# A change to a kernel

A Trainium2 kernel in Tile for eight cores. Each change is traced through the code before it is run; then its result is given, and at the end why.

## The inputs

From the reference program:

~~~python
kernel_name = 'mk_decoder_postln_d1_seqx_r8_dc769d'
~~~

The reference program's inputs, by name, type and shape, before any split over the cores:

~~~text
x: bfloat16 [2, 512, 128]
ctx_1024: bfloat16 [2, 32, 128]
L0_attn_ln1_w: bfloat16 [128]
L0_attn_ln1_b: bfloat16 [128]
L0_attn_q_w: bfloat16 [128, 128]
L0_attn_q_b: bfloat16 [128]
L0_attn_k_w: bfloat16 [128, 128]
L0_attn_k_b: bfloat16 [128]
L0_attn_v_w: bfloat16 [128, 128]
L0_attn_v_b: bfloat16 [128]
L0_attn_o_w: bfloat16 [128, 128]
L0_attn_o_b: bfloat16 [128]
L0_attn_ln2_w: bfloat16 [128]
L0_attn_ln2_b: bfloat16 [128]
L0_attn_fc_w: bfloat16 [512, 128]
L0_attn_fc_b: bfloat16 [512]
L0_attn_proj_w: bfloat16 [128, 512]
L0_attn_proj_b: bfloat16 [128]
L0_xattn_Wq: bfloat16 [128, 128]
L0_xattn_bq: bfloat16 [128]
L0_xattn_Wk: bfloat16 [128, 128]
L0_xattn_bk: bfloat16 [128]
L0_xattn_Wv: bfloat16 [128, 128]
L0_xattn_bv: bfloat16 [128]
L0_ffn_w_g: bfloat16 [128, 8]
L0_ffn_c_fc: bfloat16 [8, 128, 512]
L0_ffn_c_proj: bfloat16 [8, 512, 128]
~~~

## The kernel

This version passes the check below.

~~~python
from contextlib import ExitStack
import numpy as np
import ml_dtypes
import concourse.bass as bass
from concourse import mybir
BF = mybir.dt.bfloat16
F32 = mybir.dt.float32
ALU = mybir.AluOpType
ACT = mybir.ActivationFunctionType
AX = mybir.AxisListType
EPS = 1e-5
CAP = 320.0
SCALE = float(1.0 / np.sqrt(128.0))
def input_shard_spec():
    return {
        "x": ("core_a", ("core_b", "hbm"), None),
        "ctx_1024": ("core_a", None, None),
    }
FILL = (11, 3, 1, 5, 0, 0, 0, 0, 0, 0, 0, 0, 5, 8, 5, 6, 1, 16, 5, 9, 4, 5, 0)
RFC, RO, RP, RBK, RBV, RVB, RONE = 0, 4, 5, 6, 7, 8, 32
def _consts():
    bf = ml_dtypes.bfloat16
    p = np.arange(128)
    h, d = p // 8, p % 8
    same_h = h[:, None] == h[None, :]
    picks = np.zeros((128, 2))
    picks[[RVB + 1, RONE], 0] = 1.0
    picks[[RVB + 2, RONE], 1] = 1.0
    first = np.concatenate([np.eye(128), d[:, None] == d[None, :], picks], axis=1)
    collect = np.stack([same_h & (d[None, :] == e) for e in range(8)], axis=1)
    token = 8 * (p % 16) + p // 16
    upper = token[:, None] < token[None, :]
    eight = np.broadcast_to(p[:, None] < 8, (128, 128))
    center = np.eye(128) - 1.0 / 128
    second = np.concatenate([same_h, collect.reshape(128, 1024), center, upper, eight], axis=1)
    before = np.zeros((8, 128, 128))
    for r in range(8):
        before[r, :r, :] = 1.0
    as_bf = lambda a: np.ascontiguousarray(a.astype(np.float32).astype(bf))
    return as_bf(first), as_bf(second), as_bf(before.reshape(1024, 128))
def kernel(tc, ins, outs):
    with tc.manual_schedule():
        _body(tc, ins, outs)
def _body(tc, ins, outs):
    nc = tc.nc
    out = outs[0]
    first_np, second_np, before_np = _consts()
    c_first = nc.inline_tensor(first_np, name="c_first")
    c_second = nc.inline_tensor(second_np, name="c_second")
    c_before = nc.inline_tensor(before_np, name="c_before")
    groups = [list(range(8))]
    with (
        tc.sbuf_pool(name="w", bufs=1) as W,
        tc.sbuf_pool(name="s", bufs=1) as S,
        tc.tile_pool(name="ps", bufs=1, space=bass.MemoryType.PSUM) as P,
        ExitStack() as stack,
    ):
        def psum(bank, shape, dt=F32, name=None):
            return P.tile(shape, dt, name=name or f"ps{bank}", tag=f"b{bank}")
        nc.scalar.preload_act_table_set("natural_log_exp_and_others")
        ones = W.tile([128, 128], BF, name="ones")
        nc.vector.memset(ones[:], 1.0)
        junk = [psum(0, [128, 512], name="junk")]
        fill = iter(FILL)
        def warm(width=128):
            for _ in range(next(fill)):
                nc.tensor.matmul(junk[0][:, 512 - width : 512], lhsT=ones[:], rhs=ones[:, 0:1].to_broadcast([128, width]), start=True, stop=True)
        def load(name, shape, src, eng=None, dt=BF):
            t = W.tile(shape, dt, name=name)
            (eng or nc.sync).dma_start(out=t[:], in_=src)
            return t
        qkvb, rows, rows2 = (W.tile([128, 128], BF, name=n) for n in ("qkvb", "rows", "rows2"))
        nc.vector.memset(qkvb[:], 0.0)
        nc.vector.memset(qkvb[RONE : RONE + 1, :], 1.0)
        nc.vector.memset(rows[:], 0.0)
        nc.vector.memset(rows2[:], 0.0)
        def row(tile, i, key):
            nc.sync.dma_start(out=tile[i : i + 1, :], in_=ins[key][None, :])
        col = lambda k: ins[k][:].rearrange("(p o) -> p o", o=1)
        x_sb = W.tile([128, 128], BF, name="x_sb")
        nc.sync.dma_start(out=x_sb[:], in_=ins["x"][0, :, :].rearrange("(a b) f -> b a f", b=8))
        wq = load("wq", [128, 128], ins["L0_attn_q_w"][:, :], nc.gpsimd)
        first = load("first", [128, 258], c_first[:, :])
        wv = load("wv", [128, 128], ins["L0_attn_v_w"][:, :])
        ln1 = W.tile([128, 2], BF, name="ln1")
        nc.gpsimd.dma_start(out=ln1[:, 0:1], in_=col("L0_attn_ln1_w"))
        wk = load("wk", [128, 128], ins["L0_attn_k_w"][:, :])
        nc.gpsimd.dma_start(out=ln1[:, 1:2], in_=col("L0_attn_ln1_b"))
        row(qkvb, RVB, "L0_attn_v_b")
        row(qkvb, RVB + 1, "L0_attn_k_b")
        row(qkvb, RVB + 2, "L0_attn_q_b")
        fcw = load("fcw", [128, 4, 128], ins["L0_attn_fc_w"].rearrange("(j f) c -> f j c", j=4))
        second = load("second", [128, 1536], c_second[:, :])
        wo = load("wo", [128, 128], ins["L0_attn_o_w"][:, :])
        prw = load("prw", [128, 4, 128], ins["L0_attn_proj_w"].rearrange("c (j f) -> c j f", j=4))
        row(rows, RO, "L0_attn_o_b")
        nc.sync.dma_start(out=rows[RFC : RFC + 4, :], in_=ins["L0_attn_fc_b"][:].rearrange("(j f) -> j f", j=4))
        ln2 = W.tile([128, 2], BF, name="ln2")
        nc.sync.dma_start(out=ln2[:, 0:1], in_=col("L0_attn_ln2_w"))
        nc.sync.dma_start(out=ln2[:, 1:2], in_=col("L0_attn_ln2_b"))
        row(rows, RP, "L0_attn_proj_b")
        cfc, cpr = [], []
        def load_cfc(i):
            cfc.append(load(f"cfc{i}", [128, 4, 512], ins["L0_ffn_c_fc"][4 * i : 4 * i + 4, :, :].rearrange("e d f -> d e f")))
        load_cfc(0)
        ctx = load("ctx", [32, 128], ins["ctx_1024"][0, :, :])
        xwq = load("xwq", [128, 128], ins["L0_xattn_Wq"][:, :])
        xwk = load("xwk", [128, 128], ins["L0_xattn_Wk"][:, :])
        row(rows2, RBK, "L0_xattn_bk")
        row(rows2, RBV, "L0_xattn_bv")
        bq = load("bq", [128, 1], col("L0_xattn_bq"))
        load_cfc(1)
        xwv = load("xwv", [128, 128], ins["L0_xattn_Wv"][:, :])
        wg = load("wg", [128, 8], ins["L0_ffn_w_g"][:, :])
        pid = nc.sync.partition_id()
        before = load("before", [128, 128], c_before[bass.ds(pid * 128, 128), :])
        for i in range(8):
            cpr.append(load(f"cpr{i}", [128, 4, 128], ins["L0_ffn_c_proj"][i, :, :].rearrange("(j f) c -> f j c", j=4)))
        ident, dmat = first[:, 0:128], first[:, 128:256]
        same_h = second[:, 0:128]
        collect = second[:, 128:1152].rearrange("p (e j) -> p e j", e=8)
        center, upper, eight = second[:, 1152:1280], second[:, 1280:1408], second[:, 1408:1536]
        st = W.tile([128, 9], F32, name="st")
        nc.vector.memset(st[:, 6:8], 0.0)
        nc.vector.memset(st[:, 8:9], 128.0 * EPS)
        mhalf = W.tile([128, 1], F32, name="mhalf")
        nc.vector.memset(mhalf[:], -0.5)
        pexp = W.tile([128, 128], BF, name="pexp")
        nc.vector.memset(pexp[:], 0.0)
        vx = W.tile([128, 128], BF, name="vx")
        nc.vector.memset(vx[:], 0.0)
        allc = W.tile([128, 16], BF, name="allc")
        nc.vector.memset(allc[:], 0.0)
        def pick(i, n=128):
            return ident[:, i : i + 1].to_broadcast([128, n])
        def pick1(i):
            return first[:, 256 + i : 257 + i].to_broadcast([128, 128])
        def mm(out, lhsT, rhs, start=False, stop=False, **kw):
            nc.tensor.matmul(out, lhsT=lhsT, rhs=rhs, start=start, stop=stop, **kw)
        def stats(src, name, on_pool=False):
            nc.vector.bn_stats(out=st[:, 0:6], in_=src)
            mv = S.tile([128, 2], F32, name=name + "_mv")
            nc.vector.bn_aggr(out=mv[:], in_=st[:])
            rs = S.tile([128, 1], F32, name=name + "_rs")
            if on_pool:
                nc.gpsimd.tensor_tensor(out=rs[:], in0=mv[:, 1:2], in1=mhalf[:], op=ALU.pow)
            else:
                ln = S.tile([128, 1], F32, name=name + "_ln")
                nc.scalar.activation(out=ln[:], in_=mv[:, 1:2], func=ACT.Ln)
                nc.scalar.activation(out=rs[:], in_=ln[:], func=ACT.Exp, scale=-0.5)
            return mv, rs
        def centered(src, mv, name):
            xc = S.tile([128, 128], F32, name=name)
            nc.vector.tensor_scalar(out=xc[:], in0=src, scalar1=mv[:, 0:1], scalar2=None, op0=ALU.subtract)
            return xc
        def scaled(xc, rs, name, dt=BF):
            o = S.tile([128, 128], dt, name=name)
            nc.vector.tensor_scalar(out=o[:], in0=xc[:], scalar1=rs[:, 0:1], scalar2=None, op0=ALU.mult)
            return o
        every = W.tile([128, 1024], BF, name="every")
        cc = stack.enter_context(tc.collective(replica_groups=groups, shared_outs=[allc[:], every[:]], sems=3))
        warm(256)
        warm()
        spread = W.tile([128, 8, 128], BF, name="spread")
        nc.gpsimd.tensor_copy(
            spread[:].rearrange("p e (h d) -> p e h d", d=8),
            ident.rearrange("p (h e o) -> p e h o", e=8, o=1).to_broadcast([128, 8, 16, 8]),
        )
        mv1, rs1 = stats(x_sb[:], "ln1")
        xc1 = centered(x_sb[:], mv1, "xc1")
        xn = scaled(xc1, rs1, "xn")
        wtp = psum(6, [128, 3, 128], BF)
        wT = W.tile([128, 3, 128], BF, name="wT")
        nc.tensor.transpose(wtp[:, 0, :], wv[:], ident)
        nc.tensor.transpose(wtp[:, 2, :], wq[:], ident)
        nc.tensor.transpose(wtp[:, 1, :], wk[:], ident)
        nc.scalar.copy(wT[:], wtp[:])
        warm()
        tp = psum(1, [128, 128], BF)
        nc.tensor.transpose(tp[:], xn[:], ident)
        xnT = S.tile([128, 128], BF, name="xnT")
        nc.vector.tensor_scalar(out=xnT[:], in0=tp[:], scalar1=ln1[:, 0:1], scalar2=ln1[:, 1:2], op0=ALU.mult, op1=ALU.add)
        v_ps, ka, kb, qa, qb = psum(2, [128, 128]), psum(3, [128, 128]), psum(6, [128, 128]), psum(7, [128, 128]), psum(1, [128, 128])
        warm()
        mm(v_ps[:], qkvb[:], pick(RVB), start=True)
        mm(v_ps[:], wT[:, 0, :], xnT[:], stop=True)
        def project(out, j, bias):
            mm(out[:], wT[:, j, :], xnT[:], start=True)
            mm(out[:], qkvb[:], bias, stop=True)
        project(ka, 1, pick(RVB + 1))
        project(kb, 1, pick1(0))
        vT = S.tile([128, 128], BF, name="vT")
        nc.vector.tensor_copy(vT[:], v_ps[:])
        vr = [psum(4, [128, 4, 128]), psum(5, [128, 4, 128])]
        warm()
        for e in range(4):
            mm(vr[0][:, e, :], spread[:, e, :], vT[:], start=True, stop=True)
        project(qa, 2, pick(RVB + 2))
        for e in range(4, 8):
            mm(vr[1][:, e - 4, :], spread[:, e, :], vT[:], start=True, stop=True)
        project(qb, 2, pick1(1))
        def feature(ya, yb, name):
            ex = S.tile([128, 128], F32, name=name + "_ex")
            nc.scalar.activation(out=ex[:], in_=ya[:], func=ACT.Exp)
            f = S.tile([128, 1, 128], BF, name=name)
            nc.vector.scalar_tensor_tensor(out=f[:, 0, :], in0=ex[:], scalar=1.0, in1=yb[:], op0=ALU.min, op1=ALU.max)
            return f
        def product(out, a, f, n):
            nc.vector.tensor_tensor(out=out, in0=a, in1=f[:].to_broadcast([128, n, 128]), op=ALU.mult)
        fk = feature(ka, kb, "fk")
        pr = S.tile([128, 8, 128], BF, name="pr")
        product(pr[:, 0:4, :], vr[0][:], fk, 4)
        ks = psum(2, [128, 128])
        warm()
        mm(ks[:], dmat, fk[:, 0, :], start=True, stop=True)
        fq = feature(qa, qb, "fq")
        vs = S.tile([128, 4, 128], BF, name="vs")
        nc.scalar.copy(vs[:], vr[1][:])
        kv0, kv1, kv2 = psum(3, [128, 4, 128]), psum(6, [128, 2, 128]), psum(7, [128, 2, 128])
        ftp = psum(0, [128, 4, 128], BF)
        for j in range(4):
            nc.tensor.transpose(ftp[:, j, :], fcw[:, j, :], ident)
        warm()
        mm(kv0[:], dmat, pr[:, 0:4, :], start=True, stop=True)
        product(pr[:, 4:8, :], vs[:], fk, 4)
        fcT = W.tile([128, 4, 128], BF, name="fcT")
        nc.scalar.copy(fcT[:], ftp[:])
        wtp2 = psum(4, [128, 2, 128], BF)
        nc.tensor.transpose(wtp2[:, 0, :], wo[:], ident)
        warm()
        mm(kv1[:], dmat, pr[:, 4:6, :], start=True, stop=True)
        mm(kv2[:], dmat, pr[:, 6:8, :], start=True, stop=True)
        rd = S.tile([128, 128], BF, name="rd")
        nc.vector.tensor_tensor(out=rd[:], in0=ks[:], in1=fq[:, 0, :], op=ALU.mult)
        kvs = S.tile([128, 2, 128], BF, name="kvs")
        nc.scalar.copy(kvs[:], kv1[:])
        rr = S.tile([128, 8, 128], BF, name="rr")
        product(rr[:, 0:4, :], kv0[:], fq, 4)
        den = psum(1, [128, 128])
        warm()
        mm(den[:], same_h, rd[:], start=True, stop=True)
        lden = S.tile([128, 128], F32, name="lden")
        nc.scalar.activation(out=lden[:], in_=den[:], func=ACT.Ln)
        rden = S.tile([128, 128], F32, name="rden")
        nc.scalar.activation(out=rden[:], in_=lden[:], func=ACT.Exp, scale=-1.0)
        product(rr[:, 6:8, :], kv2[:], fq, 2)
        product(rr[:, 4:6, :], kvs[:], fq, 2)
        woT = W.tile([128, 128], BF, name="woT")
        nc.scalar.copy(woT[:], wtp2[:, 0, :])
        ptp = psum(5, [128, 4, 128], BF)
        for j in range(4):
            nc.tensor.transpose(ptp[:, j, :], prw[:, j, :], ident)
        prT = W.tile([128, 4, 128], BF, name="prT")
        nc.scalar.copy(prT[:], ptp[:])
        at = psum(2, [128, 128])
        warm()
        for e in (0, 1, 2, 3):
            mm(at[:], collect[:, e, :], rr[:, e, :], start=(e == 0))
        x1, y1, y1T = psum(3, [128, 128]), psum(6, [128, 128]), psum(7, [128, 128])
        mm(x1[:], ident, x_sb[:], start=True)
        mm(x1[:], pick(RO), rows[:])
        warm()
        for e in (6, 7, 4, 5):
            mm(at[:], collect[:, e, :], rr[:, e, :], stop=(e == 5))
        for acc, l, r in ((y1, ident, x_sb[:]), (y1T, x_sb[:], ident)):
            mm(acc[:], l, r, start=True)
            mm(acc[:], l, r)
        atT = S.tile([128, 128], BF, name="atT")
        nc.vector.tensor_tensor(out=atT[:], in0=at[:], in1=rden[:], op=ALU.mult)
        hp = psum(1, [128, 4, 128])
        for j in range(4):
            mm(hp[:, j, :], rows[:], pick(RFC + j), start=(j == 0), skip_group_check=True)
        warm()
        mm(x1[:], atT[:], woT[:], stop=True)
        mm(y1[:], atT[:], woT[:])
        mm(y1T[:], woT[:], atT[:])
        mv2, rs2 = stats(x1[:], "ln2")
        nc.scalar.preload_act_table_set("gelu_and_others")
        xc2 = centered(x1[:], mv2, "xc2")
        for i in (RO, RP):
            mm(y1[:], pick(i), rows[:])
            mm(y1T[:], rows[:], pick(i))
        ctp = psum(4, [128, 32], BF)
        nc.tensor.transpose(ctp[:], ctx[:], ident[0:32, 0:32])
        ctxT = W.tile([128, 32], BF, name="ctxT")
        nc.vector.tensor_copy(ctxT[:], ctp[:])
        side = psum(5, [128, 512], name="side")
        mm(side[:, 0:128], xwq[:], center, start=True, stop=True)
        xn2 = scaled(xc2, rs2, "xn2")
        wqc = W.tile([128, 128], BF, name="wqc")
        nc.vector.tensor_copy(wqc[:], side[:, 0:128])
        junk[0] = psum(0, [128, 512], name="junk")
        warm()
        tp2 = psum(2, [128, 128], BF)
        nc.tensor.transpose(tp2[:], xn2[:], ident)
        xn2T = S.tile([128, 128], BF, name="xn2T")
        nc.vector.tensor_scalar(out=xn2T[:], in0=tp2[:], scalar1=ln2[:, 0:1], scalar2=ln2[:, 1:2], op0=ALU.mult, op1=ALU.add)
        warm()
        for j in range(4):
            mm(hp[:, j, :], fcT[:, j, :], xn2T[:], stop=(j == 3), skip_group_check=True)
        hT = S.tile([128, 4, 128], BF, name="hT")
        nc.scalar.activation(out=hT[:], in_=hp[:], func=ACT.Gelu)
        nc.scalar.preload_act_table_set("natural_log_exp_and_others")
        mm(side[:, 128:160], xwk[:], ctxT[:], start=True)
        mm(side[:, 128:160], rows2[:], pick(RBK, 32), stop=True)
        kT = W.tile([128, 32], BF, name="kT")
        nc.vector.tensor_copy(kT[:], side[:, 128:160])
        warm()
        mm(side[:, 160:192], wqc[:], kT[:], start=True, stop=True)
        mm(side[:, 192:224], bq[:].to_broadcast([128, 128]), kT[:], start=True, stop=True)
        gm = W.tile([128, 32], BF, name="gm")
        brep = W.tile([128, 32], F32, name="brep")
        nc.vector.tensor_scalar(out=gm[:], in0=side[:, 160:192], scalar1=SCALE, scalar2=None, op0=ALU.mult)
        nc.vector.tensor_scalar(out=brep[:], in0=side[:, 192:224], scalar1=SCALE, scalar2=None, op0=ALU.mult)
        warm()
        for j in range(4):
            mm(y1[:], hT[:, j, :], prT[:, j, :], stop=(j == 3))
        for j in range(4):
            mm(y1T[:], prT[:, j, :], hT[:, j, :], stop=(j == 3))
        mva, rsa = stats(y1[:], "lna", on_pool=True)
        y1Ts = S.tile([128, 128], BF, name="y1Ts")
        nc.vector.tensor_copy(y1Ts[:], y1T[:])
        mm(side[0:32, 224:352], ctxT[:], xwv[:], start=True)
        mm(side[0:32, 224:352], pick(RBV, 32), rows2[:], stop=True)
        mm(side[:, 352:360], ones[:], wg[:], start=True, stop=True)
        warm()
        sc = psum(2, [128, 32])
        mm(sc[:], y1Ts[:], gm[:], start=True, stop=True)
        nsg = W.tile([128, 8], F32, name="nsg")
        nc.scalar.copy(vx[0:32, :], side[0:32, 224:352])
        nc.scalar.mul(nsg[:], side[:, 352:360], -1.0)
        sb = S.tile([128, 32], F32, name="sb")
        nc.vector.scalar_tensor_tensor(out=sb[:], in0=sc[:], scalar=rsa[:, 0:1], in1=brep[:], op0=ALU.mult, op1=ALU.add)
        nmx = S.tile([128, 1], F32, name="nmx")
        nc.vector.tensor_reduce(out=nmx[:], in_=sb[:], axis=AX.X, op=ALU.max, negate=True)
        z = S.tile([128, 128], F32, name="z")
        nc.vector.tensor_scalar(out=z[:], in0=y1[:], scalar1=mva[:, 0:1], scalar2=rsa[:, 0:1], op0=ALU.subtract, op1=ALU.mult)
        ssum = S.tile([128, 1], F32, name="ssum")
        nc.scalar.activation(out=pexp[:, 0:32], in_=sb[:], func=ACT.Exp, bias=nmx[:], accum_out=ssum[:])
        rsum = S.tile([128, 1], F32, name="rsum")
        nc.vector.reciprocal(rsum[:], ssum[:])
        warm()
        tpb = psum(2, [128, 128], BF)
        nc.tensor.transpose(tpb[:], pexp[:], ident)
        pT = S.tile([128, 128], BF, name="pT")
        nc.vector.tensor_copy(pT[:], tpb[:])
        av = psum(4, [128, 128])
        warm()
        mm(av[:], pT[:], vx[:], start=True, stop=True)
        y2 = S.tile([128, 128], F32, name="y2")
        nc.vector.scalar_tensor_tensor(out=y2[:], in0=av[:], scalar=rsum[:, 0:1], in1=z[:], op0=ALU.mult, op1=ALU.add)
        y2b = S.tile([128, 128], BF, name="y2b")
        nc.scalar.copy(y2b[:], y2[:])
        mvb, rsb = stats(y2[:], "lnb")
        nc.scalar.preload_act_table_set("gelu_and_others")
        yc = centered(y2[:], mvb, "yc")
        warm()
        tpr = psum(7, [128, 128], BF)
        nc.tensor.transpose(tpr[:], y2b[:], ident)
        y2T = S.tile([128, 128], BF, name="y2T")
        nc.vector.tensor_copy(y2T[:], tpr[:])
        lg = psum(7, [128, 8])
        warm()
        mm(lg[:], y2T[:], wg[:], start=True, stop=True)
        ub = scaled(yc, rsb, "ub")
        lgs = S.tile([128, 1, 8], F32, name="lgs")
        nc.vector.scalar_tensor_tensor(out=lgs[:, 0, :], in0=nsg[:], scalar=mvb[:, 0:1], in1=lg[:], op0=ALU.mult, op1=ALU.add)
        tpu = psum(2, [128, 128], BF)
        warm()
        nc.tensor.transpose(tpu[:], ub[:], ident)
        m8 = S.tile([128, 8, 1], F32, name="m8")
        nc.vector.max(out=m8[:, :, 0], in_=lgs[:, 0, :])
        uT = S.tile([128, 128], BF, name="uT")
        nc.vector.tensor_copy(uT[:], tpu[:])
        msk = S.tile([128, 2, 8], BF, name="msk")
        nc.vector.tensor_tensor(out=msk[:], in0=lgs[:].to_broadcast([128, 2, 8]), in1=m8[:, 0:2, :].to_broadcast([128, 2, 8]), op=ALU.is_equal)
        mskf = msk[:].rearrange("p a b -> p (a b)")
        dl = S.tile([128, 1], F32, name="dl")
        nc.vector.tensor_scalar(out=dl[:], in0=m8[:, 0, :], scalar1=m8[:, 1, :], scalar2=rsb[:, 0:1], op0=ALU.subtract, op1=ALU.mult)
        th = S.tile([128, 1], F32, name="th")
        nc.scalar.activation(out=th[:], in_=dl[:], func=ACT.Tanh, scale=0.5)
        h2 = [None] * 8
        def up(e):
            t = psum((4, 5, 6)[e % 3], [128, 4, 128])
            for j in range(4):
                mm(t[:, j, :], cfc[e // 4][:, e % 4, 128 * j : 128 * j + 128], uT[:], start=True, stop=True)
            h2[e] = S.tile([128, 4, 128], BF, name=f"h2_{e}")
            nc.scalar.activation(out=h2[e][:], in_=t[:], func=ACT.Gelu)
        ye = [None] * 8
        def down(e):
            ye[e] = psum((1, 2, 7, 0)[e % 4], [128, 128])
            for j in range(4):
                mm(ye[e][:], h2[e][:, j, :], cpr[e][:, j, :], start=(j == 0), stop=(j == 3))
        warm()
        up(0)
        cnt = psum(7, [128, 16])
        mm(cnt[:], ones[:], mskf, start=True, stop=True)
        cnts = S.tile([1, 16], BF, name="cnts")
        nc.vector.tensor_copy(cnts[:], cnt[0:1, :])
        inc = cc.remote_dma_broadcast_einops(allc[0:8, :], cnts[:], remote_sem=cc.sems[0], repeat="R p f -> S (R p) f")
        cc.wait_inc(cc.sems[0], inc, acquire=[allc[:]])
        rk = psum(3, [128, 16])
        mm(rk[:], upper, mskf, start=True)
        up(1)
        u = scaled(yc, rsb, "u", F32)
        pp = S.tile([128, 2, 1], F32, name="pp")
        nc.vector.tensor_scalar(out=pp[:, 0, :], in0=th[:], scalar1=0.5, scalar2=0.5, op0=ALU.mult, op1=ALU.add)
        nc.vector.tensor_scalar(out=pp[:, 1, :], in0=th[:], scalar1=-0.5, scalar2=0.5, op0=ALU.mult, op1=ALU.add)
        wp = S.tile([128, 2, 8], F32, name="wp")
        nc.vector.tensor_tensor(out=wp[:], in0=msk[:], in1=pp[:].to_broadcast([128, 2, 8]), op=ALU.mult)
        acc = [u, None]
        def combine(e):
            nacc = S.tile([128, 128], F32, name=f"acc{e}")
            prev = acc[e % len(acc)]
            if prev is None:
                nc.vector.tensor_scalar(out=nacc[:], in0=ye[e][:], scalar1=we[:, e : e + 1], scalar2=None, op0=ALU.mult)
            else:
                nc.vector.scalar_tensor_tensor(out=nacc[:], in0=ye[e][:], scalar=we[:, e : e + 1], in1=prev[:], op0=ALU.mult, op1=ALU.add)
            acc[e % len(acc)] = nacc
        up(2)
        down(0)
        mm(rk[:], before[:], allc[:])
        mm(rk[:, 8:16], eight, allc[:, 0:8], stop=True)
        up(3)
        down(1)
        wkp = S.tile([128, 16], F32, name="wkp")
        nc.vector.scalar_tensor_tensor(out=wkp[:], in0=rk[:], scalar=CAP, in1=wp[:].rearrange("p a b -> p (a b)"), op0=ALU.is_lt, op1=ALU.mult)
        we = S.tile([128, 8], F32, name="we")
        nc.vector.tensor_tensor(out=we[:], in0=wkp[:, 0:8], in1=wkp[:, 8:16], op=ALU.add)
        up(4)
        down(2)
        up(5)
        combine(0)
        combine(1)
        down(3)
        up(6)
        combine(2)
        down(4)
        up(7)
        nc.scalar.preload_act_table_set("natural_log_exp_and_others")
        combine(3)
        down(5)
        combine(4)
        down(6)
        combine(5)
        both = S.tile([128, 128], F32, name="both")
        nc.vector.tensor_tensor(out=both[:], in0=acc[0][:], in1=acc[1][:], op=ALU.add)
        acc = [both]
        down(7)
        combine(6)
        combine(7)
        acc = acc[0]
        mvc, rsc = stats(acc[:], "lnc")
        ac = centered(acc[:], mvc, "ac")
        fin = scaled(ac, rsc, "fin")
        for h, eng in ((0, nc.sync), (1, nc.scalar)):
            half = every[:, 512 * h : 512 * h + 512]
            inc = cc.remote_dma_broadcast_einops(half, fin[64 * h : 64 * h + 64, :], remote_sem=cc.sems[1 + h], repeat="R (b a) f -> S (R a) (b f)", sizes=dict(b=4))
            cc.wait_inc(cc.sems[1 + h], inc, acquire=[half])
            eng.dma_start(out=out.rearrange("b (p k) c -> (b p) (k c)", k=8)[:, 512 * h : 512 * h + 512], in_=half)
~~~

## The check

Each version is built for the chip and then run in the instruction-level simulator with its race detector on. The run must end, and the outputs must be finite and agree with the reference within bounds. A version can fail by a data race, a semaphore race, a deadlock, NaN or inf, wrong values, a read of memory that it has not written, or a refusal by the build. The simulator fills memory that was never written with NaN and refuses most reads of bytes that still belong to an earlier tile. Tile gives a tile its slot at its first write; tiles of one tag take their slots in the order in which the code first writes them, while other ready work may be reordered; a deadlock over slots is found when the kernel is built.

## Change 1, to the kernel above

~~~diff
--- before.py
+++ after.py
@@ -28,8 +28,7 @@
     picks[[RVB + 2, RONE], 1] = 1.0
     first = np.concatenate([np.eye(128), d[:, None] == d[None, :], picks], axis=1)
     collect = np.stack([same_h & (d[None, :] == e) for e in range(8)], axis=1)
-    token = 8 * (p % 16) + p // 16
-    upper = token[:, None] < token[None, :]
+    upper = p[:, None] < p[None, :]
     eight = np.broadcast_to(p[:, None] < 8, (128, 128))
     center = np.eye(128) - 1.0 / 128
     second = np.concatenate([same_h, collect.reshape(128, 1024), center, upper, eight], axis=1)
@@ -77,8 +76,7 @@
         def row(tile, i, key):
             nc.sync.dma_start(out=tile[i : i + 1, :], in_=ins[key][None, :])
         col = lambda k: ins[k][:].rearrange("(p o) -> p o", o=1)
-        x_sb = W.tile([128, 128], BF, name="x_sb")
-        nc.sync.dma_start(out=x_sb[:], in_=ins["x"][0, :, :].rearrange("(a b) f -> b a f", b=8))
+        x_sb = load("x_sb", [128, 128], ins["x"][0, :, :])
         wq = load("wq", [128, 128], ins["L0_attn_q_w"][:, :], nc.gpsimd)
         first = load("first", [128, 258], c_first[:, :])
         wv = load("wv", [128, 128], ins["L0_attn_v_w"][:, :])
@@ -455,6 +453,7 @@
         fin = scaled(ac, rsc, "fin")
         for h, eng in ((0, nc.sync), (1, nc.scalar)):
             half = every[:, 512 * h : 512 * h + 512]
-            inc = cc.remote_dma_broadcast_einops(half, fin[64 * h : 64 * h + 64, :], remote_sem=cc.sems[1 + h], repeat="R (b a) f -> S (R a) (b f)", sizes=dict(b=4))
+            src = fin[:].rearrange("(a h b) f -> h a b f", h=2, b=4)[h]
+            inc = cc.remote_dma_broadcast_einops(half, src, remote_sem=cc.sems[1 + h], repeat="R a b f -> S (R a) (b f)")
             cc.wait_inc(cc.sems[1 + h], inc, acquire=[half])
             eng.dma_start(out=out.rearrange("b (p k) c -> (b p) (k c)", k=8)[:, 512 * h : 512 * h + 512], in_=half)
~~~

### Trace

1. The hunks in order.
   - `_consts`: `token` goes away and `upper` becomes `p[:, None] < p[None, :]`. It is still 128x128, in columns 1280:1408 of `second`.
   - `x_sb`: now `load("x_sb", [128, 128], ins["x"][0, :, :])`, on the sync queue, BF, pool `W`.
   - Tail: `src = fin[:].rearrange("(a h b) f -> h a b f", h=2, b=4)[h]` replaces `fin[64*h : 64*h+64, :]`, and the pattern becomes `R a b f -> S (R a) (b f)`. Semaphores `cc.sems[1]` and `cc.sems[2]`, `half` and the out DMA are kept.

2. Load. The old pattern `(a b) f -> b a f`, b=8, put token 8a+b on partition 16b+a: partition 0 token 0, partition 1 token 8, partition 17 token 9, partition 127 token 127. Now partition p holds token p. `load` allocates `W.tile(shape, dt, name=name)` and issues `nc.sync.dma_start`, so name, size, dtype, queue and queue position match the old lines. `ins["x"][0]` is 128 rows of 128 columns on this core, as `before` with 128-row blocks and the eight 16-row output groups imply. Size and writer are unchanged.

3. Does any consumer before the router know the old order? `stats`, `centered` and `scaled` work per partition. `transpose(tp, xn)` puts tokens on the free axis. `dmat`, `same_h`, `collect` and `spread` contract over feature partitions and keep the token column. `x1`, `y1` use `ident` with `x_sb` and give token rows; `y1T` uses `x_sb` as lhsT and gives token columns. `at * rden` matches column by column. `fcw`, `prw` and `wo` carry no token axis. Cross attention takes its scores per token over 32 context columns, and `pT` against `vx` contracts over context. All are equivariant under a token permutation, so the order is free there.

4. Router rank. `mm(rk, upper, mskf)` gives rk[j] = sum over i of upper[i, j] * mskf[i]. With partition equal to token, an earlier token is i < j, which is the new `upper`. Row 0 counts nothing, row 64 counts tokens 0..63, row 127 counts 0..126. Had only one of the two changed, ranks would be wrong; both changed. `before` and `eight` use core indices and totals from `cnt`, which sums all tokens. `allc[0:8]` and its wait are untouched. The values 0 and 1 are exact in bf16. This closes on the new `upper` line.

5. Output map. `out.rearrange("b (p k) c -> (b p) (k c)", k=8)` wants, on row 16R+a, columns 512h + 128b + f, token 8a+4h+b. The new `(a h b)` with h=2, b=4 leaves a=16, and partition is 8a+4h+b. For h=0: a=0 takes partitions 0..3, a=7 takes 56..59, a=15 takes 120..123. For h=1: 4..7, 60..63, 124..127. Each half has 64 rows of 256 bytes, and its destination is 16 partitions by 512 columns per sender. The shapes agree and token equals partition, so the logical map is right.

6. Is the new source operand legal? Its dims are [8 rows, 16], [1 row, 4], [1, 128]; the first two cannot merge. The Trainium skill (DMA: Bandwidth & Descriptors) warns that an SBUF-side DMA pattern whose non-leading dim steps whole partitions builds and runs but mis-addresses on the chip, with a shape-register destination exempt. If `src` went out as one raw operand, b=1 would read 256 bytes further along partition 8a, past `fin`. The old source was 64 adjacent partitions, so one traversal could keep the partition in dim 0. The old einops also decomposed `(b a)` and placed `b` in columns, so one side had to cross partitions in a later dim there too. How `remote_dma_broadcast_einops` splits its pattern is not printed. This risk stays open; the page describes the chip, and reports no build refusal.

7. Ordering. `fin` is written whole by `scaled` on VectorE before either broadcast. Both halves only read it, on disjoint partitions. `inc` comes from each call, and `wait_inc` is given that call's count. `acquire=[half]` precedes the `dma_start` of that half. The two halves of `every` are columns 0:512 and 512:1024, disjoint. No race is added.

8. Space and engines. No tile is added, constants keep their sizes, and PSUM tags are untouched. No compute engine receives the strided partition view.

9. Weighing. Load, rank mask and output map change together and agree. The riskiest access is the two-level partition source `src`. Logically it is closed by `(a h b)` against `(p k)`, k=8, while its physical lowering rests on the unseen helper. If it fails, wrong values from the mis-addressed source come first, or else a builder refusal. The forecast is a narrow pass.

Verdict before the run: it passes the check (chance of passing: 56 in 100).

### Result

The version was refused by the build.

~~~text
AssertionError: an SBUF operand that walks partition rows in a dim other than its first is built with AP.rearrange_multi_partition, not passed as a plain AP: AP(tensor=Tile(name='fin_680', shape=VecI64([128, 128]), dtype=dt.bfloat16, base_partition=0, manual_sbuf_range=None, manual_base_name=None, donated_from=None), offset=0, ap=[[1024, 16], [128, 4], [1, 128]], const_val=None, runtime_checks=(), dep_tracking_offset=None)
~~~

## Trying a fix

Step 6 isolates this operand: the message's `[[1024, 16], [128, 4], [1, 128]]` is `src` over `fin`, with rows of 128 elements. The builder refuses its second partition walk. The repair passes `fin[:]` plainly and leaves `(a k)` to einops, as `(b a)` was, avoiding strided selection.

~~~diff
--- before.py
+++ after.py
@@ -157,5 +157,5 @@
             return o
         every = W.tile([128, 1024], BF, name="every")
-        cc = stack.enter_context(tc.collective(replica_groups=groups, shared_outs=[allc[:], every[:]], sems=3))
+        cc = stack.enter_context(tc.collective(replica_groups=groups, shared_outs=[allc[:], every[:]], sems=2))
         warm(256)
         warm()
@@ -452,8 +452,7 @@
         ac = centered(acc[:], mvc, "ac")
         fin = scaled(ac, rsc, "fin")
+        inc = cc.remote_dma_broadcast_einops(every[:], fin[:], remote_sem=cc.sems[1], repeat="R (a k) f -> S (R a) (k f)", sizes=dict(k=8))
+        cc.wait_inc(cc.sems[1], inc, acquire=[every[:]])
         for h, eng in ((0, nc.sync), (1, nc.scalar)):
             half = every[:, 512 * h : 512 * h + 512]
-            src = fin[:].rearrange("(a h b) f -> h a b f", h=2, b=4)[h]
-            inc = cc.remote_dma_broadcast_einops(half, src, remote_sem=cc.sems[1 + h], repeat="R a b f -> S (R a) (b f)")
-            cc.wait_inc(cc.sems[1 + h], inc, acquire=[half])
             eng.dma_start(out=out.rearrange("b (p k) c -> (b p) (k c)", k=8)[:, 512 * h : 512 * h + 512], in_=half)
~~~

The source is now the plain 128 by 128 `fin[:]`. With k=8, token 8a+k lands on row 16R+a, columns 128k onward, matching both output slices. One semaphore covers all of `every`, so each output DMA waits for it. The remaining risk is that the helper accepts a factored partition axis only with the old nesting, or limits the doubled payload. The old `(b a)` call makes acceptance likely. Chance of passing: 80 in 100.

The patched version passed the check.

The run confirms that the build accepts `fin[:]` with the `(a k)` split in the `repeat` string, and that the outputs agree; it was not run on a chip. The patch cures the fault for the check and keeps the token order. It gives up the two separate half broadcasts: both output DMAs now wait for one count. The hunk that sets `sems=2` was not tested alone, so its need is not proven.

## Why change 1 failed

The deciding rule is the message's own: an SBUF operand may walk partition rows beyond its first dim only when it is built with `AP.rearrange_multi_partition`. The Trainium skill (DMA: Bandwidth & Descriptors) gives the likely ground: partitions of an SBUF-side DMA pattern come from dim 0 only. Before the change, `fin[64 * h : 64 * h + 64, :]` kept its rows in one partition dim, and the helper received the `(b a)` split as a string.

On a chip. The build refuses this version, so no program exists and nothing reaches a chip.

The trace in hindsight. Step 6 went wrong in its conclusion. It found the operand, its dims and the skill's rule against non-leading partition steps, then left the risk open because the page "reports no build refusal" and the helper's split is not printed. The operand could be written out from the diff, as the step did, and the message quotes it with those same dims: it broke the rule as it was passed, however the helper would have split it.

The same step softened this by arguing that, with the old einops, "one side had to cross partitions in a later dim there too". That compares different things: the old operand was a plain slice with one partition dim, and `(b a)` appeared only in the `repeat` string. The change moved the split into the AP; the patched version moves it back into the string and passes.

Step 9 then forecast a narrow pass and put wrong values ahead of a refusal. Step 5 was right on the token map, but a correct map says nothing on whether the operand is legal.

To carry over. When a change views an SBUF tile through a `rearrange` that splits its partition rows and passes it to a DMA or remote broadcast, write out the AP's steps. If any dim after the first steps whole rows, do not pass it as a plain AP, even when the element map is right. The message names `AP.rearrange_multi_partition` as the way to build such an operand, which was not tried here; the patch instead passes a plain tile and leaves the split to the `repeat` string.
